# Long convolution with generated kernels, then a 4-bit gated feed-forward layer

A Trainium2 kernel in Tile, and a series of changes to it. Each change is traced through the code, then its result is given.

The kernel builds 64 convolution kernels from state-space parameters, stores them padded in DRAM, and convolves four blocks of 16 heads on the tensor engine with fp16 high and low parts. Int4 weights are unpacked into fp8 integers `m`, stored to a DRAM tile `md`, and reloaded with rows on partitions into `wgu` and `wd`. `gu_chain` and `dn_chain` accumulate in PSUM and rescale the partial sum between weight groups by ratios of scales. `roll` interleaves the chains with the generators for unpacking, convolution and kernel building, while `later` and `advance` decide at which step a store or `reload` is written. Semaphores are generated from the order in which the code writes its instructions, so a read is tied only to writes that stand before it.

## The inputs

The reference program's inputs, by name, type and shape:

~~~text
x: float32 [32, 64, 1024]
itok_B_8_3872: int32 [32]
L0_cond_log_dt: float32 [64]
L0_cond_C: float32 [64, 64, 2]
L0_cond_log_A_real: float32 [64, 64]
L0_cond_A_imag: float32 [64, 64]
L0_cond_D: float32 [64]
L0_ffn_gate_qweight: int32 [128, 2752]
L0_ffn_gate_scales: float16 [8, 2752]
L0_ffn_gate_zeros: int32 [8, 344]
L0_ffn_up_qweight: int32 [128, 2752]
L0_ffn_up_scales: float16 [8, 2752]
L0_ffn_up_zeros: int32 [8, 344]
L0_ffn_down_qweight: int32 [344, 1024]
L0_ffn_down_scales: float16 [22, 1024]
L0_ffn_down_zeros: int32 [22, 128]
~~~

## The kernel

This version passes the check below.

~~~python
from contextlib import ExitStack
import numpy as np
import concourse.bass as bass
import concourse.tile as tile
from concourse import mybir
from concourse._compat import with_exitstack
F32 = mybir.dt.float32
F16 = mybir.dt.float16
BF16 = mybir.dt.bfloat16
F8 = mybir.dt.float8e4
I32 = mybir.dt.int32
U16 = mybir.dt.uint16
AF = mybir.ActivationFunctionType
ALU = mybir.AluOpType
PSUM = bass.MemoryType.PSUM
DRAM = bass.MemoryType.DRAM
B, H, L, N = 32, 64, 1024, 64
INTER = 2752
GH, GI = 8, 22
NT = 43
KSCALE = 64.0
MAGIC = 12582912.0
LOG2E = 1.4426950408889634
LN2_HI = 0.693359375
LN2_LO = -2.12194440e-4
TWO_PI = 6.283185307179586
def split_bits(v, *bits):
    parts = []
    for b in bits:
        e = np.floor(np.log2(abs(v)))
        q = 2.0 ** (e - b + 1)
        p = np.floor(v / q) * q
        parts.append(float(p))
        v -= p
    return parts + [float(np.float32(v))]
C1, C2, C3 = split_bits(TWO_PI, 8, 8)
NCONST = 76
def shape_constants():
    c = np.zeros((128, NCONST), np.float32)
    c[:, 0:32] = np.arange(32)
    c[:, 32:64] = 32 * np.arange(32)
    c[:64, 64], c[64:, 64] = 0.0, -0.25
    c[:64, 65], c[64:, 65] = -0.25, 0.0
    c[:64, 66], c[64:, 66] = 2.0, -2.0
    c[:, 67] = np.float32(np.pi / 2)
    c[:, 68:76] = np.arange(128)[:, None] + 128 * np.arange(8)[None, :]
    return c
def head_coefficients(nc, keep, temp, prm, sgn):
    kept = ("wh", "wl", "na", "ab")
    t = lambda name, *s: (keep if name in kept else temp).tile([128] + list(s or (H,)), F32, name=name)
    ts, tt, stt = nc.vector.tensor_scalar, nc.vector.tensor_tensor, nc.vector.scalar_tensor_tensor
    gt = nc.gpsimd.tensor_tensor
    def expm1_parts(x, tag, w):
        k, r, q, p2 = t(tag + "k", w), t(tag + "r", w), t(tag + "q", w), t(tag + "p", w)
        ts(k, x, LOG2E, MAGIC, ALU.mult, ALU.add)
        ts(k, k, -MAGIC, None, ALU.add)
        stt(r, k, -LN2_HI, x, ALU.mult, ALU.add)
        stt(r, k, -LN2_LO, r, ALU.mult, ALU.add)
        ts(p2.bitcast(I32), k, 127.0, 8388608.0, ALU.add, ALU.mult)
        ts(q, r, 1.0 / 5040, None, ALU.mult)
        for c in (1 / 720, 1 / 120, 1 / 24, 1 / 6, 0.5, 1.0):
            stt(q, q, c, r, ALU.add, ALU.mult)
        return q, p2
    ex = t("ex", 2 * H)
    ts(ex, prm[:, 0:2, :].rearrange("p k h -> p (k h)"), -87.0, 88.0, ALU.max, ALU.min)
    q, p2 = expm1_parts(ex, "e1", 2 * H)
    stt(ex, q, 1.0, p2, ALU.add, ALU.mult)
    ea, dt = ex[:, :H], ex[:, H:]
    aim, cr, ci = prm[:, 2, :], prm[:, 3, :], prm[:, 4, :]
    na, w = t("na"), t("w")
    stt(na, ea, -1.0, dt, ALU.mult, ALU.mult)
    tt(w, aim, dt, ALU.mult)
    wh, wl, m = t("wh"), t("wl"), t("wm")
    ts(wh, w, 1.0 / TWO_PI, MAGIC / 8192.0, ALU.mult, ALU.add)
    ts(wh, wh, -MAGIC / 8192.0, None, ALU.add)
    stt(wl, wh, -C1, w, ALU.mult, ALU.add)
    stt(wl, wh, -C2, wl, ALU.mult, ALU.add)
    stt(wl, wh, -C3, wl, ALU.mult, ALU.add)
    ts(m, wh, MAGIC, -MAGIC, ALU.add, ALU.add)
    tt(wh, wh, m, ALU.subtract)
    ts(wl, wl, 1.0 / TWO_PI, None, ALU.mult)
    fr, sn, sh = t("fr"), t("sn"), t("sh")
    tt(fr, wh, wl, ALU.add)
    ts(fr, fr, 0.5, -0.5, ALU.min, ALU.max)
    yield dict(wh=wh, wl=wl, na=na)
    nc.scalar.activation(sh, fr, AF.Sin, scale=3.1415925)
    nc.scalar.activation(sn, fr, AF.Sin, scale=6.283185)
    d, u1, u2 = t("d"), t("u1"), t("u2")
    gt(u1, ea, ea, ALU.mult)
    gt(u2, aim, aim, ALU.mult)
    gt(d, u1, u2, ALU.add)
    x2 = t("x2")
    ts(x2, na, -87.0, None, ALU.max)
    q, p2 = expm1_parts(x2, "e2", H)
    em, e = t("em"), t("e")
    tt(em, q, p2, ALU.mult)
    stt(e, q, 1.0, p2, ALU.add, ALU.mult)
    stt(em, p2, -1.0, em, ALU.add, ALU.add)
    nc.vector.reciprocal(d, d)
    sd = t("sd", 2, H)
    ts(sd[:, 0], d, sgn, None, ALU.mult)
    ts(sd[:, 1], d, 2.0, None, ALU.mult)
    cm, nn = t("cm"), t("nn", 2, H)
    stt(cm, sh, -2.0, sh, ALU.mult, ALU.mult)
    stt(nn[:, 0], cm, 1.0, em, ALU.add, ALU.mult)
    tt(nn[:, 1], e, sn, ALU.mult)
    tt(nn[:, 0], nn[:, 0], cm, ALU.add)
    two = lambda a: a.unsqueeze(1).to_broadcast([128, 2, H])
    p, q, gg = t("pp", 2, H), t("qq", 2, H), t("gg", 2, H)
    tt(p, nn, two(ea), ALU.mult)
    tt(q, nn, two(aim), ALU.mult)
    tt(gg[:, 0], q[:, 1], p[:, 0], ALU.subtract)
    tt(gg[:, 1], q[:, 0], p[:, 1], ALU.add)
    tt(p, gg, two(cr), ALU.mult)
    tt(q, gg, two(ci), ALU.mult)
    ab = t("ab", 2, H)
    tt(ab[:, 0], p[:, 0], q[:, 1], ALU.add)
    tt(ab[:, 1], p[:, 1], q[:, 0], ALU.subtract)
    tt(ab, ab, sd, ALU.mult)
    yield dict(al=ab[:, 0], be=ab[:, 1])
def decay_tables(nc, pool, co, cst, h0):
    xd = pool.tile([128, 8, 64], F32, name="xd", bufs=2)
    for h in range(8):
        nc.scalar.activation(xd[:, h, :], cst[:, 0:64], AF.Exp, scale=co["na"][:, h0 + h:h0 + h + 1])
    return xd
def phase_tables(nc, pool, co, cst, h0, nh):
    ts, tt, stt = nc.vector.tensor_scalar, nc.vector.tensor_tensor, nc.vector.scalar_tensor_tensor
    hs = slice(h0, h0 + nh)
    idx = cst[:, 0:64].unsqueeze(1).to_broadcast([128, nh, 64])
    per = lambda a, n: a[:, hs].unsqueeze(2).to_broadcast([128, nh, n])
    t = lambda name, n: pool.tile([128, 8, n], F32, name=name)[:, :nh, :]
    off1, off2, hpi = cst[:, 64:65], cst[:, 65:66], cst[:, 67:68]
    ph, pl = t("ph", 64), t("pl", 64)
    nc.gpsimd.tensor_tensor(pl, per(co["wl"], 64), idx, ALU.mult)
    tt(ph, per(co["wh"], 64), idx, ALU.mult)
    r1, r2 = t("r1", 64), t("r2", 32)
    ts(r1, ph, off1, MAGIC, ALU.add, ALU.add)
    ts(r2, ph[:, :, 32:], off2, MAGIC, ALU.add, ALU.add)
    stt(r1, r1, MAGIC, ph, ALU.subtract, ALU.subtract)
    stt(r2, r2, MAGIC, ph[:, :, 32:], ALU.subtract, ALU.subtract)
    stt(r1, r1, off1, pl, ALU.subtract, ALU.subtract)
    stt(r2, r2, off2, pl[:, :, 32:], ALU.subtract, ALU.subtract)
    ts(r1.bitcast(I32), r1.bitcast(I32), 0x7FFFFFFF, None, ALU.bitwise_and)
    ts(r2.bitcast(I32), r2.bitcast(I32), 0x7FFFFFFF, None, ALU.bitwise_and)
    nc.scalar.activation(r1, r1, AF.Sin, bias=hpi, scale=-6.283185)
    nc.scalar.activation(r2, r2, AF.Sin, bias=hpi, scale=-6.283185)
    return r1, r2
def kernel_factors(nc, pool, co, xd, s1, s2, h0, nh):
    tt = nc.vector.tensor_tensor
    per = lambda a: a[:, h0:h0 + nh].unsqueeze(2).to_broadcast([128, nh, 32])
    t = lambda name: pool.tile([128, 8, 32], F32, name=name, bufs=2)[:, :nh, :]
    e1, e2 = t("e1t"), t("e2t")
    tt(e2, xd[:, :, :32], s1[:, :, :32], ALU.mult)
    tt(e1, per(co["al"]), s1[:, :, 32:], ALU.mult)
    tt(s2, per(co["be"]), s2, ALU.mult)
    tt(e1, e1, s2, ALU.add)
    tt(e1, e1, xd[:, :, 32:], ALU.mult)
    return e1, e2
class Core:
    def __init__(self, ctx, tc, io):
        self.tc, self.nc, self.io = tc, tc.nc, io
        pool = lambda name, **k: ctx.enter_context(tc.tile_pool(name=name, **k))
        self.keep = pool("keep", bufs=1)
        self.cv = pool("cv", bufs=2)
        self.fw = pool("fw", bufs=2)
        self.up_stack = ExitStack()
        self.up = self.up_stack.enter_context(tc.tile_pool(name="up", bufs=2, side="right"))
        self.dram = pool("dram", bufs=1, space=DRAM)
        self.ps_ch = pool("ps_ch", bufs=6, space=PSUM)
        self.ps_cv = pool("ps_cv", bufs=2, space=PSUM)
        self.lag = 0.0
        self.kpad, self.sg, self.t0, self.us = {}, {}, {}, {}
        self.delayed, self.tick = [], 0
        keep = self.keep
        self.wgu = keep.tile([128, GH, 2 * INTER], F8, name="wgu")
        self.xh = keep.tile([128, 8, 512], F16, name="xh")
        self.xl = keep.tile([128, 8, 512], F16, name="xl")
        self.ih = keep.tile([128, 21, 512], F16, name="ih")
        self.il = keep.tile([128, 21, 512], F16, name="il")
        self.ic = keep.tile([128, 512], F16, name="ic")
    def pool_first(self, out, a, b, op):
        with self.tc.high_priority(offset=300):
            self.nc.gpsimd.tensor_tensor(out, a, b, op)
    def dve(self, ns):
        self.lag = max(-3000.0, min(3000.0, self.lag + ns))
    def act(self, ns):
        self.lag = max(-3000.0, min(3000.0, self.lag - ns))
    def load_params(self, kg):
        nc, io = self.nc, self.io
        self.kg = kg
        self.prm = kg.tile([128, 5, H], F32, name="prm")
        nc.sync.dma_start(self.prm, io["prm"])
        self.cst = self.keep.tile([128, NCONST], F32, name="cst")
        nc.sync.dma_start(self.cst, io["cst"])
    def load_small(self):
        nc, io, kg = self.nc, self.io, self.kg
        self.lens = kg.tile([128, B], I32, name="lens")
        nc.sync.dma_start(self.lens, io["lens"])
        self.drow = self.keep.tile([1, H], F32, name="drow")
        nc.sync.dma_start(self.drow, io["drow"])
        self.sgu = kg.tile([128, NT, GH], F16, name="sgu")
        nc.sync.dma_start(self.sgu, io["sgu"])
        self.sdn = kg.tile([128, GH, GI], F16, name="sdn")
        nc.sync.dma_start(self.sdn, io["sdn"])
    def masks(self):
        nc = self.nc
        nc.vector.tensor_scalar(self.drow, self.drow, KSCALE, None, ALU.mult)
        lf = self.kg.tile([128, B], F32, name="lf")
        nc.vector.tensor_copy(lf, self.lens)
        self.mask = self.keep.tile([128, 8, B], F32, name="mask")
        nc.vector.tensor_tensor(
            self.mask,
            self.cst[:, 68:76].unsqueeze(2).to_broadcast([128, 8, B]),
            lf.unsqueeze(1).to_broadcast([128, 8, B]),
            ALU.is_lt,
        )
        nc.vector.tensor_scalar(self.mask, self.mask, 1.0 / KSCALE, None, ALU.mult)
    def scale_ratios(self, s16, nt, g, name, last_factor):
        nc, keep = self.nc, self.keep
        ratio = keep.tile([128, nt, g - 1], F32, name=name + "r")
        last = keep.tile([128, nt], F32, name=name + "l")
        s = self.sc.tile([128, nt, g], F32, name="sc_s", tag="sc_s")
        z = self.sc.tile([128, nt, g], F32, name="sc_z", tag="sc_z")
        nc.vector.tensor_copy(s, s16)
        for t0, t1, p0, p1, f in last_factor:
            nc.vector.tensor_scalar(last[p0:p1, t0:t1], s[p0:p1, t0:t1, g - 1], f, None, ALU.mult)
        nc.vector.tensor_scalar(z, s, 0.0, 2.0 ** -60, ALU.is_equal, ALU.mult)
        nc.vector.tensor_tensor(s, s, z, ALU.add)
        nc.vector.reciprocal(z, s)
        nc.vector.tensor_tensor(ratio, s[:, :, : g - 1], z[:, :, 1:], ALU.mult)
        return ratio, last
    def make_kernel(self, pool, e1, e2, h0, nh):
        nc = self.nc
        q = self.ps_cv.tile([32, 8, 32], F32, name="kq", tag="cv")[:, :nh, :]
        for h in range(nh):
            nc.tensor.matmul(q[:, h, :], e1[:, h, :], e2[:, h, :], start=True, stop=True)
        ks = pool.tile([32, 8, 32], F32, name="ks", bufs=2)[:, :nh, :]
        kb = pool.tile([32, 2, 8, 32], F16, name="kb", bufs=2)[:, :, :nh, :]
        nc.scalar.activation(ks, q, AF.Copy, scale=KSCALE)
        nc.vector.tensor_tensor(ks[0:1, :, 0], ks[0:1, :, 0], self.drow[:, h0:h0 + nh], ALU.add)
        nc.vector.tensor_copy(kb[:, 0], ks)
        nc.vector.tensor_tensor(kb[:, 1], ks, kb[:, 0], ALU.subtract)
        kp = self.dram.tile([nh, 2, 1152], F16, name=f"kp{h0}")
        nc.sync.dma_start(kp[:, :, 0:128], self.zero[:nh])
        for k in range(2):
            nc.sync.dma_start(kp[:, k, 128:].rearrange("h (a b) -> a h b", b=32), kb[:, k])
        for h in range(nh):
            self.kpad[h0 + h] = (kp, h)
    def group(self, pool, h0, nh, xd):
        nc, co = self.nc, self.co
        s1, s2 = phase_tables(nc, pool, co, self.cst, h0, nh)
        self.dve(2000)
        yield
        e1, e2 = kernel_factors(nc, pool, co, xd[:, h0 % 8:h0 % 8 + nh], s1, s2, h0, nh)
        self.dve(1000)
        yield
        self.make_kernel(pool, e1, e2, h0, nh)
        yield
    def groups(self, pool, starts):
        for h0 in starts:
            xd = decay_tables(self.nc, pool, self.co, self.cst, h0)
            self.act(2500)
            yield
            yield from self.group(pool, h0, 8, xd)
    def conv_load(self, h0):
        nc = self.nc
        u = self.cv.tile([128, 8, 4, B], F32, name="u")
        nc.sync.dma_start(u, self.io["xF"][:, h0:h0 + 4, :].rearrange("(c p) h b -> p c h b", p=128))
        uh = self.cv.tile([128, 8, 4, B], F16, name="uh")
        ul = self.cv.tile([128, 8, 4, B], F16, name="ul")
        nc.vector.tensor_copy(uh, u)
        self.dve(600)
        if h0 < 16:
            nc.vector.tensor_tensor(ul, u, uh, ALU.subtract)
        else:
            self.pool_first(ul, u, uh, ALU.subtract)
        return uh, ul
    def toeplitz(self, h):
        kp, r = self.kpad[h]
        t0 = self.cv.tile([128, 2, L], F16, name="t0", bufs=3)
        self.nc.sync.dma_start(
            t0, bass.AP(kp.tensor, kp.offset + r * 2304 + 1, ap=[[1, 128], [1152, 2], [1, L]])
        )
        return t0
    def conv_head(self, hh):
        nc = self.nc
        h = hh % 16
        for k in (hh, hh + 1):
            if k // 4 not in self.us and k // 16 == hh // 16:
                self.us[k // 4] = self.conv_load(4 * (k // 4))
        for k in (hh, hh + 1, hh + 2):
            if k not in self.t0 and k // 16 == hh // 16 and k in self.kpad:
                self.t0[k] = self.toeplitz(k)
        uh, ul = self.us[hh // 4]
        t0 = self.t0[hh]
        if h % 2 == 0:
            self.cq = self.ps_cv.tile([128, 8, 2, B], F32, name="cq", tag="cv")
        q = self.cq
        for d in range(8):
            for k, (lw, uu) in enumerate(((0, uh), (0, ul), (1, uh))):
                nc.tensor.matmul(
                    q[:, d:, h % 2, :], t0[:, lw, 128 * d:128 * d + 128], uu[:, 0:8 - d, h % 4, :],
                    start=(d == 0 and k == 0 and h % 2 == 0), stop=(d == 7 and k == 2 and h % 2 == 1),
                    skip_group_check=True,
                )
            yield
        if h % 2 == 1:
            ts = slice(32 * (h - 1), 32 * (h + 1))
            y = self.cv.tile([128, 8, 2, B], F32, name="y")
            nc.vector.tensor_tensor(
                y, q, self.mask.unsqueeze(2).to_broadcast([128, 8, 2, B]), ALU.mult)
            yv = y.rearrange("p g h b -> p g (h b)")
            nc.scalar.copy(self.xh[:, :, ts], yv)
            self.pool_first(self.xl[:, :, ts], yv, self.xh[:, :, ts], ALU.subtract)
            self.dve(660)
            self.act(570)
    def conv(self, blk):
        for h in range(16):
            yield from self.conv_head(16 * blk + h)
    def unpack(self, src, zsrc, dst, rows, w):
        nc, up = self.nc, self.up
        ts = nc.vector.tensor_scalar
        lanes = lambda t: t.bitcast(F16).rearrange("p (w k) -> p w k", k=2)
        p = up.tile([128, 512], I32, name="upk_p")[:rows, :w]
        nc.sync.dma_start(p, src)
        zr = up.tile([128, 64], I32, name="upk_zr")[:rows, :w // 8]
        nc.sync.dma_start(zr, zsrc)
        z = [up.tile([128, 64, 8], F16, name=f"upk_z{k}")[:rows, :w // 8, :] for k in range(2)]
        zi = up.tile([128, 4, 64], I32, name="upk_zi", bufs=1)[:rows, :, :w // 8]
        for k in range(4):
            ts(zi[:, k, :], zr, 4 * k, 0x000F000F, ALU.logical_shift_right, ALU.bitwise_and)
        for half in range(2):
            zv = zi.bitcast(U16).rearrange("p k (w j) -> p w k j", j=2)[:, :, :, half]
            ts(z[0][:, :, 4 * half:4 * half + 4], zv, 1025.0, None, ALU.add)
        ts(z[1], z[0], -960.0, None, ALU.add)
        self.dve(1200)
        zf = [t.rearrange("p w k -> p (w k)") for t in z]
        m = up.tile([128, 8, 512], F8, name="upk_m")[:rows, :, :w]
        yield
        for k in range(4):
            if k == 2:
                ts(p, p, 8, None, ALU.logical_shift_right)
                self.dve(350)
            mask, one = ((0x000F000F, 0x64006400), (0x00F000F0, 0x54005400))[k % 2]
            a = up.tile([128, 512], I32, name="upk_a", bufs=3)[:rows, :w]
            ts(a, p, mask, one, ALU.bitwise_and, ALU.bitwise_or)
            self.dve(350)
            for half in range(2):
                on_dve = (k + 4 * half) in PACE[5]
                if on_dve:
                    self.dve(600)
                (nc.vector if on_dve else nc.gpsimd).tensor_tensor(
                    m[:, k + 4 * half, :], lanes(a)[:, :, half], zf[k % 2], ALU.subtract, saturate=False)
                if not on_dve:
                    yield
        self.later(PACE[3], lambda: nc.sync.dma_start(dst.rearrange("(r j) w -> r j w", j=8), m))
    def later(self, ticks, what):
        self.delayed.append((self.tick + ticks, what))
    def advance(self):
        self.tick += 1
        due = [w for t, w in self.delayed if t <= self.tick]
        self.delayed = [(t, w) for t, w in self.delayed if t > self.tick]
        for w in due:
            w()
    def unpack_gu(self, which, w0, w):
        md = self.dram.tile([L, w], F8, name=f"m{which}{w0}")
        yield from self.unpack(
            self.io["qgu"][which, :, w0:w0 + w], self.io["zgu"][which, :, w0 // 8:(w0 + w) // 8], md, 128, w)
        pieces = [(0, min(w, 2688 - w0), 2688 * which + w0)]
        if w0 + w > 2688:
            pieces.append((2688 - w0, w, 5376 + 64 * which))
        def reload():
            for a, b, d in pieces:
                self.nc.sync.dma_start(self.wgu[:, :, d:d + b - a], md[:, a:b].rearrange("(g p) w -> p g w", p=128))
        self.later(PACE[4], reload)
    def unpack_dn(self, i, w0, w):
        rows = (128, 128, 88)[i]
        md = self.dram.tile([rows * 8, w], F8, name=f"md{i}_{w0}")
        yield from self.unpack(
            self.io["qdn"][128 * i:128 * i + rows, w0:w0 + w],
            self.io["zdn"][128 * i:128 * i + rows, w0 // 8:(w0 + w) // 8], md, rows, w)
        ng = rows * 8 // 128
        def reload():
            self.nc.sync.dma_start(
                self.wd[:, 8 * i:8 * i + ng, w0:w0 + w], md[:ng * 128, :].rearrange("(g p) w -> p g w", p=128))
            if i == 2:
                for half in range(2):
                    self.nc.sync.dma_start(self.wd[64 * half:64 * half + 64, 21, w0:w0 + w], md[640:704, :])
        self.later(PACE[4], reload)
    def rescale(self, q, col):
        if self.lag <= 0:
            self.dve(660)
            self.nc.vector.tensor_scalar(q, q, col, None, ALU.mult)
        else:
            self.act(580)
            self.nc.scalar.activation(q, q, AF.Copy, scale=col)
    def gu_chain(self, ct, blk):
        nc = self.nc
        q = self.ps_ch.tile([128, 512], F32, name="chq", tag="ch")
        for g in range(GH):
            lw = self.wgu[:, g, 128 * ct:128 * ct + 128]
            nc.tensor.matmul(q, lw, self.xh[:, g, :], start=(g == 0), stop=False, skip_group_check=True)
            nc.tensor.matmul(q, lw, self.xl[:, g, :], start=False, stop=(g == GH - 1), skip_group_check=True)
            if g < GH - 1:
                self.rescale(q, self.rgu[:, ct, g:g + 1])
                yield
        last = self.lgu[:, ct:ct + 1]
        if ct < 21:
            sg = self.fw.tile([128, 512], F32, name="sg", bufs=2)
            nc.scalar.activation(sg, q, AF.Silu, scale=last)
            self.act(580)
            self.sg[ct] = sg
        elif ct < 42:
            i = ct - 21
            v = self.fw.tile([128, 512], F32, name="v", bufs=2)
            nc.vector.scalar_tensor_tensor(v, q, last, self.sg.pop(i), ALU.mult, ALU.mult)
            nc.scalar.copy(self.ih[:, i, :], v)
            self.dve(660)
            self.act(520)
            self.pool_first(self.il[:, i, :], v, self.ih[:, i, :], ALU.subtract)
        else:
            sg = self.fw.tile([128, 512], F32, name="sg", bufs=2)
            v = self.fw.tile([128, 512], F32, name="v", bufs=2)
            a, b = slice(0, 64), slice(64, 128)
            nc.scalar.activation(sg[b], q[a], AF.Silu, scale=last[a])
            nc.vector.scalar_tensor_tensor(v[b], q[b], last[b], sg[b], ALU.mult, ALU.mult)
            nc.scalar.copy(self.ic[b], v[b])
            nc.vector.tensor_tensor(self.ic[a], v[b], self.ic[b], ALU.subtract)
        yield
    def dn_chain(self, nt, blk):
        nc = self.nc
        q = self.ps_ch.tile([128, 512], F32, name="chq", tag="ch")
        for g in range(GI):
            lw = self.wd[:, g, 128 * nt:128 * nt + 128]
            if g < 21:
                nc.tensor.matmul(q, lw, self.ih[:, g, :], start=(g == 0), stop=False, skip_group_check=True)
                nc.tensor.matmul(q, lw, self.il[:, g, :], start=False, stop=False, skip_group_check=True)
                self.rescale(q, self.rdn[:, nt, g:g + 1])
                yield
            else:
                nc.tensor.matmul(q, lw, self.ic, start=False, stop=True, skip_group_check=True)
        xr = self.fw.tile([128, 512], F32, name="xr", bufs=2)
        rows, cols = slice(128 * nt, 128 * nt + 128), slice(512 * blk, 512 * blk + 512)
        nc.sync.dma_start(xr, self.io["xT"].rearrange("l h b -> l (h b)")[rows, cols])
        o = self.fw.tile([128, 512], F16, name="o", bufs=2)
        nc.scalar.activation(o, q, AF.Copy, scale=self.ldn[:, nt:nt + 1])
        self.act(580)
        if blk < 3:
            nc.gpsimd.tensor_tensor(xr, xr, o, ALU.add)
        else:
            nc.vector.tensor_tensor(xr, xr, o, ALU.add)
        nc.sync.dma_start(self.io["out"][rows, cols], xr)
        yield
def roll(items, width, sides, lead):
    items, active, clock = list(items), [], 0
    credit = {}
    def begin():
        item = items.pop(0)
        for key in sides:
            if key[0] == "dn" and item[0] == "gu" and item[1] == key[1] + 1:
                for side, _ in sides[key]:
                    for _ in side:
                        pass
        active.append(item)
        return item
    def room():
        return items and len(active) < width(items[0])
    while items or active:
        while room() and clock >= lead * len(active):
            begin()
        for c in list(active):
            kind, blk, gen = c
            try:
                next(gen)
            except StopIteration:
                active.remove(c)
                if room():
                    next(begin()[2])
            if kind == "dn" and any(a[0] == "gu" and a[1] == blk for a in active):
                continue
            for side, rate in sides.get((kind, blk), ()):
                credit[side] = credit.get(side, 0.0) + rate
                while credit[side] >= 1:
                    credit[side] -= 1
                    next(side, None)
        clock += 1
GU_CHUNKS = [(0, 512), (512, 512), (1024, 512), (1536, 512), (2048, 512), (2560, 192)]
@with_exitstack
def tile_ssm_ffn(ctx, tc, io, blocks=4):
    nc = tc.nc
    c = Core(ctx, tc, io)
    ctx.enter_context(c.up_stack)
    keep = c.keep
    def drain(gens):
        for u in gens:
            for _ in u:
                c.advance()
                yield
        while c.delayed:
            c.advance()
            yield
    unpack_it = drain(
        [c.unpack_gu(which, w0, w) for w0, w in GU_CHUNKS for which in range(2)]
        + [c.unpack_dn(i, w0, 512) for i in range(3) for w0 in (0, 512)])
    def pump(n):
        for _ in range(n):
            next(unpack_it, None)
    if PACE[2]:
        ctx.enter_context(tc.manual_schedule(engines={mybir.EngineType.SP}))
    with tc.tile_pool(name="kg", bufs=1) as kg, ExitStack() as kst:
        with tc.tile_pool(name="kc", bufs=1) as kc:
            c.load_params(kc)
            c.kg = kg
            c.zero = keep.tile([8, 2, 128], F16, name="zero")
            nc.vector.memset(c.zero, 0.0)
            warm = kc.tile([128, 1], F32, name="warm")
            nc.scalar.activation(warm, c.cst[:, 0:1], AF.Exp)
            steps = head_coefficients(nc, keep, kc, c.prm, c.cst[:, 66:67])
            co = c.co = next(steps)
            c.load_small()
            xd = decay_tables(nc, kg, co, c.cst, 0)
            co.update(next(steps))
        c.sc = kst.enter_context(tc.tile_pool(name="sc", bufs=1))
        g0 = c.group(kg, 0, 4, xd)
        next(g0)
        next(g0)
        c.masks()
        next(g0)
        pump(1)
        g1 = c.group(kg, 4, 4, xd)
        for _ in g1:
            pump(2)
        rest = c.groups(kg, (8, 16, 24))
        conv = c.conv(0)
        for i, _ in enumerate(conv):
            if i % PACE[0] == 0:
                pump(1)
            if i in PACE[6]:
                next(rest, None)
            if i == PACE[7]:
                c.rgu, c.lgu = c.scale_ratios(c.sgu, NT, GH, "gu", [
                    (0, 21, 0, 128, 1.0), (21, 42, 0, 128, 0.0625), (42, 43, 0, 64, 1.0), (42, 43, 64, 128, 0.0625)])
                c.rdn, c.ldn = c.scale_ratios(c.sdn, GH, GI, "dn", [(0, 8, 0, 128, 16.0)])
        for _ in rest:
            pass
    wp = ctx.enter_context(tc.tile_pool(name="wdp", bufs=1))
    c.wd = wp.tile([128, GI, L], F8, name="wd")
    def late_groups():
        c.up_stack.close()
        with tc.tile_pool(name="kg2", bufs=1, side="right") as kg2:
            yield from c.groups(kg2, (32, 40, 48, 56))
    order = []
    for i in range(21):
        order += [i, 21 + i]
    order.append(42)
    items, sides = [], {("gu", 0): [(unpack_it, PACE[1])], ("gu", 1): [(late_groups(), 0.1)]}
    for blk in range(blocks):
        items += [("gu", blk, c.gu_chain(ct, blk)) for ct in order]
        items += [("dn", blk, c.dn_chain(nt, blk)) for nt in range(8)]
        if blk + 1 < blocks:
            sides[("dn", blk)] = [(c.conv(blk + 1), 1.0), (unpack_it, PACE[1])]
    roll(items, lambda item: 4 if item[:2] == ("dn", blocks - 1) else 6, sides, 1.34)
PACE = (16, 0.3, 0, 0, 0, (7, 3), (2, 6, 20, 44), 40)
def layout(x, itok_B_8_3872, L0_cond_log_dt, L0_cond_C, L0_cond_log_A_real, L0_cond_A_imag, L0_cond_D,
           L0_ffn_gate_qweight, L0_ffn_gate_scales, L0_ffn_gate_zeros, L0_ffn_up_qweight, L0_ffn_up_scales,
           L0_ffn_up_zeros, L0_ffn_down_qweight, L0_ffn_down_scales, L0_ffn_down_zeros):
    A = np.asarray
    xt = A(x).transpose(2, 1, 0)
    C = A(L0_cond_C)
    log_dt = np.broadcast_to(A(L0_cond_log_dt)[None, :], (N, H))
    prm = np.stack([A(L0_cond_log_A_real).T, log_dt, A(L0_cond_A_imag).T, C[:, :, 0].T, C[:, :, 1].T], 1)
    gs, us, ds = A(L0_ffn_gate_scales), A(L0_ffn_up_scales), A(L0_ffn_down_scales)
    cols = np.concatenate([gs[:, :2688], us[:, :2688], gs[:, 2688:], us[:, 2688:]], 1)
    zgu = np.stack([A(L0_ffn_gate_zeros), A(L0_ffn_up_zeros)], 0)
    io = {
        "xT": xt,
        "xF": xt.reshape(8, 128, H, B)[:, ::-1].reshape(L, H, B),
        "prm": np.concatenate([prm, prm], 0),
        "cst": shape_constants(),
        "drow": A(L0_cond_D)[None, :],
        "lens": np.broadcast_to(A(itok_B_8_3872)[None, :], (128, B)),
        "sgu": cols.reshape(GH, NT, 128).transpose(2, 1, 0),
        "sdn": ds.reshape(GI, 8, 128).transpose(2, 1, 0),
        "zgu": np.repeat(zgu, 16, 1),
        "zdn": np.repeat(A(L0_ffn_down_zeros), 16, 0),
        "qgu": np.stack([A(L0_ffn_gate_qweight), A(L0_ffn_up_qweight)], 0),
        "qdn": A(L0_ffn_down_qweight),
    }
    return {k: np.ascontiguousarray(v) for k, v in io.items()}
def kernel(**inputs):
    import concourse.bacc as bacc
    from concourse.bass_utils import run_bass_kernel_spmd
    arrays = layout(**inputs)
    nc = bacc.Bacc("TRN2", target_bir_lowering=False, num_devices=1)
    io = {k: nc.dram_tensor(k, v.shape, mybir.dt.from_np(v.dtype), kind="ExternalInput").ap()
          for k, v in arrays.items()}
    io["out"] = nc.dram_tensor("out", (L, H * B), F32, kind="ExternalOutput").ap()
    with tile.TileContext(nc) as tc:
        tile_ssm_ffn(tc, io)
    r = run_bass_kernel_spmd(nc, [arrays], core_ids=[0])
    out = r.results[0]["out"].reshape(L, H, B)
    return np.ascontiguousarray(out.transpose(2, 1, 0))
~~~

## The check

Each version is built for the chip and then run in the instruction-level simulator with its race detector on. The run must end, and the outputs must be finite and agree with the reference within bounds. A version can fail by a data race (a PSUM bank conflict among them), a semaphore race, a deadlock, NaN or inf, wrong values, a read of memory that it has not written, or a refusal by the build. The simulator fills memory that was never written with NaN and refuses most reads of bytes that still belong to an earlier tile. Tile gives a tile its slot at its first write; tiles of one tag take their slots in the order in which the code first writes them, while other ready work may be reordered; a deadlock over slots is found when the kernel is built.

## Change 1, to the kernel above

This one passes the check and is taken as given; some later changes start from it.

~~~diff
--- before.py
+++ after.py
@@ -533,11 +533,11 @@
         rest = c.groups(kg, (8, 16, 24))
         conv = c.conv(0)
         for i, _ in enumerate(conv):
-            if i % PACE[0] == 0:
+            if i % 16 == 0:
                 pump(1)
-            if i in PACE[6]:
+            if i in (2, 6, 20, 44):
                 next(rest, None)
-            if i == PACE[7]:
+            if i == 40:
                 c.rgu, c.lgu = c.scale_ratios(c.sgu, NT, GH, "gu", [
                     (0, 21, 0, 128, 1.0), (21, 42, 0, 128, 0.0625), (42, 43, 0, 64, 1.0), (42, 43, 64, 128, 0.0625)])
                 c.rdn, c.ldn = c.scale_ratios(c.sdn, GH, GI, "dn", [(0, 8, 0, 128, 16.0)])
~~~

## Change 2, to the kernel above

This one passes the check and is taken as given; a later change starts from it.

~~~diff
--- before.py
+++ after.py
@@ -505,8 +505,6 @@
     def pump(n):
         for _ in range(n):
             next(unpack_it, None)
-    if PACE[2]:
-        ctx.enter_context(tc.manual_schedule(engines={mybir.EngineType.SP}))
     with tc.tile_pool(name="kg", bufs=1) as kg, ExitStack() as kst:
         with tc.tile_pool(name="kc", bufs=1) as kc:
             c.load_params(kc)
~~~

## Change 3, to the kernel above

This one passes the check and is taken as given; a later change starts from it.

~~~diff
--- before.py
+++ after.py
@@ -372,7 +372,7 @@
         def reload():
             for a, b, d in pieces:
                 self.nc.sync.dma_start(self.wgu[:, :, d:d + b - a], md[:, a:b].rearrange("(g p) w -> p g w", p=128))
-        self.later(PACE[4], reload)
+        self.later(0, reload)
     def unpack_dn(self, i, w0, w):
         rows = (128, 128, 88)[i]
         md = self.dram.tile([rows * 8, w], F8, name=f"md{i}_{w0}")
~~~

## Change 4, on top of change 1

~~~diff
--- before.py
+++ after.py
@@ -35,6 +35,8 @@
     return parts + [float(np.float32(v))]
 C1, C2, C3 = split_bits(TWO_PI, 8, 8)
 NCONST = 76
+DVE_NIBBLES = (3, 7)
+UNPACK_RATE = 0.3
 def shape_constants():
     c = np.zeros((128, NCONST), np.float32)
     c[:, 0:32] = np.arange(32)
@@ -346,14 +348,14 @@
             ts(a, p, mask, one, ALU.bitwise_and, ALU.bitwise_or)
             self.dve(350)
             for half in range(2):
-                on_dve = (k + 4 * half) in PACE[5]
+                on_dve = (k + 4 * half) in DVE_NIBBLES
                 if on_dve:
                     self.dve(600)
                 (nc.vector if on_dve else nc.gpsimd).tensor_tensor(
                     m[:, k + 4 * half, :], lanes(a)[:, :, half], zf[k % 2], ALU.subtract, saturate=False)
                 if not on_dve:
                     yield
-        self.later(PACE[3], lambda: nc.sync.dma_start(dst.rearrange("(r j) w -> r j w", j=8), m))
+        self.later(0, lambda: nc.sync.dma_start(dst.rearrange("(r j) w -> r j w", j=8), m))
     def later(self, ticks, what):
         self.delayed.append((self.tick + ticks, what))
     def advance(self):
@@ -372,7 +374,7 @@
         def reload():
             for a, b, d in pieces:
                 self.nc.sync.dma_start(self.wgu[:, :, d:d + b - a], md[:, a:b].rearrange("(g p) w -> p g w", p=128))
-        self.later(PACE[4], reload)
+        self.later(0, reload)
     def unpack_dn(self, i, w0, w):
         rows = (128, 128, 88)[i]
         md = self.dram.tile([rows * 8, w], F8, name=f"md{i}_{w0}")
@@ -380,13 +382,11 @@
             self.io["qdn"][128 * i:128 * i + rows, w0:w0 + w],
             self.io["zdn"][128 * i:128 * i + rows, w0 // 8:(w0 + w) // 8], md, rows, w)
         ng = rows * 8 // 128
-        def reload():
-            self.nc.sync.dma_start(
-                self.wd[:, 8 * i:8 * i + ng, w0:w0 + w], md[:ng * 128, :].rearrange("(g p) w -> p g w", p=128))
-            if i == 2:
-                for half in range(2):
-                    self.nc.sync.dma_start(self.wd[64 * half:64 * half + 64, 21, w0:w0 + w], md[640:704, :])
-        self.later(PACE[4], reload)
+        self.nc.sync.dma_start(
+            self.wd[:, 8 * i:8 * i + ng, w0:w0 + w], md[:ng * 128, :].rearrange("(g p) w -> p g w", p=128))
+        if i == 2:
+            for half in range(2):
+                self.nc.sync.dma_start(self.wd[64 * half:64 * half + 64, 21, w0:w0 + w], md[640:704, :])
     def rescale(self, q, col):
         if self.lag <= 0:
             self.dve(660)
@@ -505,8 +505,6 @@
     def pump(n):
         for _ in range(n):
             next(unpack_it, None)
-    if PACE[2]:
-        ctx.enter_context(tc.manual_schedule(engines={mybir.EngineType.SP}))
     with tc.tile_pool(name="kg", bufs=1) as kg, ExitStack() as kst:
         with tc.tile_pool(name="kc", bufs=1) as kc:
             c.load_params(kc)
@@ -553,14 +551,13 @@
     for i in range(21):
         order += [i, 21 + i]
     order.append(42)
-    items, sides = [], {("gu", 0): [(unpack_it, PACE[1])], ("gu", 1): [(late_groups(), 0.1)]}
+    items, sides = [], {("gu", 0): [(unpack_it, UNPACK_RATE)], ("gu", 1): [(late_groups(), 0.1)]}
     for blk in range(blocks):
         items += [("gu", blk, c.gu_chain(ct, blk)) for ct in order]
         items += [("dn", blk, c.dn_chain(nt, blk)) for nt in range(8)]
         if blk + 1 < blocks:
-            sides[("dn", blk)] = [(c.conv(blk + 1), 1.0), (unpack_it, PACE[1])]
+            sides[("dn", blk)] = [(c.conv(blk + 1), 1.0), (unpack_it, UNPACK_RATE)]
     roll(items, lambda item: 4 if item[:2] == ("dn", blocks - 1) else 6, sides, 1.34)
-PACE = (16, 0.3, 0, 0, 0, (7, 3), (2, 6, 20, 44), 40)
 def layout(x, itok_B_8_3872, L0_cond_log_dt, L0_cond_C, L0_cond_log_A_real, L0_cond_A_imag, L0_cond_D,
            L0_ffn_gate_qweight, L0_ffn_gate_scales, L0_ffn_gate_zeros, L0_ffn_up_qweight, L0_ffn_up_scales,
            L0_ffn_up_zeros, L0_ffn_down_qweight, L0_ffn_down_scales, L0_ffn_down_zeros):
~~~

The change removes `PACE` in favour of literals, `DVE_NIBBLES` and `UNPACK_RATE`, and has `unpack_dn` issue its loads of `wd` directly instead of through `later`. Two things are to be checked: whether every use of `PACE` is gone with its value preserved, and whether the store of `m` into `md` is issued before the loads of `wd` that read `md`.

The version it starts from uses `PACE` seven more times. `PACE[5]` becomes `DVE_NIBBLES` with the same members, `PACE[3]` and the `PACE[4]` of `unpack_gu` become 0, and both `PACE[1]` become 0.3. The test of `PACE[2]`, which is 0, goes, and the `PACE[4]` of `unpack_dn` goes with its `later`. No use is left, and the first place holds.

`unpack` does not issue its store. `self.later(0, ...)` appends it to `delayed`, and `advance` issues it, which `drain` calls after a yield. Each chunk yields 7 times, so the thirteenth generator, `unpack_dn` with `i` 0 and `w0` 0, covers steps 85 to 91. Step 92 resumes it: `unpack` appends the store and returns, and the load into `self.wd` is issued at once, ahead of that step's `advance`.

`ng` is 8, so the load reads all 1024 by 512 elements of the DRAM tile `md0_0`. Nothing written earlier fills that tile, so the load waits for no producer, and the store behind it is ordered only as a write after a read. The load takes unwritten memory, which is NaN.

Verdict: it produces NaN or inf.

Result: the version produced NaN or inf.

~~~text
NonfiniteError: md0_0_2159 has 524288 nan elements, 100%
~~~

## Change 5, on top of change 1

This one passes the check and is taken as given; some later changes start from it.

~~~diff
--- before.py
+++ after.py
@@ -35,6 +35,8 @@
     return parts + [float(np.float32(v))]
 C1, C2, C3 = split_bits(TWO_PI, 8, 8)
 NCONST = 76
+DVE_NIBBLES = (3, 7)
+UNPACK_RATE = 0.3
 def shape_constants():
     c = np.zeros((128, NCONST), np.float32)
     c[:, 0:32] = np.arange(32)
@@ -346,14 +348,14 @@
             ts(a, p, mask, one, ALU.bitwise_and, ALU.bitwise_or)
             self.dve(350)
             for half in range(2):
-                on_dve = (k + 4 * half) in PACE[5]
+                on_dve = (k + 4 * half) in DVE_NIBBLES
                 if on_dve:
                     self.dve(600)
                 (nc.vector if on_dve else nc.gpsimd).tensor_tensor(
                     m[:, k + 4 * half, :], lanes(a)[:, :, half], zf[k % 2], ALU.subtract, saturate=False)
                 if not on_dve:
                     yield
-        self.later(PACE[3], lambda: nc.sync.dma_start(dst.rearrange("(r j) w -> r j w", j=8), m))
+        self.later(0, lambda: nc.sync.dma_start(dst.rearrange("(r j) w -> r j w", j=8), m))
     def later(self, ticks, what):
         self.delayed.append((self.tick + ticks, what))
     def advance(self):
@@ -372,7 +374,7 @@
         def reload():
             for a, b, d in pieces:
                 self.nc.sync.dma_start(self.wgu[:, :, d:d + b - a], md[:, a:b].rearrange("(g p) w -> p g w", p=128))
-        self.later(PACE[4], reload)
+        self.later(0, reload)
     def unpack_dn(self, i, w0, w):
         rows = (128, 128, 88)[i]
         md = self.dram.tile([rows * 8, w], F8, name=f"md{i}_{w0}")
@@ -386,7 +388,7 @@
             if i == 2:
                 for half in range(2):
                     self.nc.sync.dma_start(self.wd[64 * half:64 * half + 64, 21, w0:w0 + w], md[640:704, :])
-        self.later(PACE[4], reload)
+        self.later(0, reload)
     def rescale(self, q, col):
         if self.lag <= 0:
             self.dve(660)
@@ -505,8 +507,6 @@
     def pump(n):
         for _ in range(n):
             next(unpack_it, None)
-    if PACE[2]:
-        ctx.enter_context(tc.manual_schedule(engines={mybir.EngineType.SP}))
     with tc.tile_pool(name="kg", bufs=1) as kg, ExitStack() as kst:
         with tc.tile_pool(name="kc", bufs=1) as kc:
             c.load_params(kc)
@@ -553,14 +553,13 @@
     for i in range(21):
         order += [i, 21 + i]
     order.append(42)
-    items, sides = [], {("gu", 0): [(unpack_it, PACE[1])], ("gu", 1): [(late_groups(), 0.1)]}
+    items, sides = [], {("gu", 0): [(unpack_it, UNPACK_RATE)], ("gu", 1): [(late_groups(), 0.1)]}
     for blk in range(blocks):
         items += [("gu", blk, c.gu_chain(ct, blk)) for ct in order]
         items += [("dn", blk, c.dn_chain(nt, blk)) for nt in range(8)]
         if blk + 1 < blocks:
-            sides[("dn", blk)] = [(c.conv(blk + 1), 1.0), (unpack_it, PACE[1])]
+            sides[("dn", blk)] = [(c.conv(blk + 1), 1.0), (unpack_it, UNPACK_RATE)]
     roll(items, lambda item: 4 if item[:2] == ("dn", blocks - 1) else 6, sides, 1.34)
-PACE = (16, 0.3, 0, 0, 0, (7, 3), (2, 6, 20, 44), 40)
 def layout(x, itok_B_8_3872, L0_cond_log_dt, L0_cond_C, L0_cond_log_A_real, L0_cond_A_imag, L0_cond_D,
            L0_ffn_gate_qweight, L0_ffn_gate_scales, L0_ffn_gate_zeros, L0_ffn_up_qweight, L0_ffn_up_scales,
            L0_ffn_up_zeros, L0_ffn_down_qweight, L0_ffn_down_scales, L0_ffn_down_zeros):
~~~

## Change 6, on top of change 3

~~~diff
--- before.py
+++ after.py
@@ -270,10 +270,7 @@
         ul = self.cv.tile([128, 8, 4, B], F16, name="ul")
         nc.vector.tensor_copy(uh, u)
         self.dve(600)
-        if h0 < 16:
-            nc.vector.tensor_tensor(ul, u, uh, ALU.subtract)
-        else:
-            self.pool_first(ul, u, uh, ALU.subtract)
+        self.pool_first(ul, u, uh, ALU.subtract)
         return uh, ul
     def toeplitz(self, h):
         kp, r = self.kpad[h]
@@ -346,14 +343,10 @@
             ts(a, p, mask, one, ALU.bitwise_and, ALU.bitwise_or)
             self.dve(350)
             for half in range(2):
-                on_dve = (k + 4 * half) in PACE[5]
-                if on_dve:
-                    self.dve(600)
-                (nc.vector if on_dve else nc.gpsimd).tensor_tensor(
+                nc.gpsimd.tensor_tensor(
                     m[:, k + 4 * half, :], lanes(a)[:, :, half], zf[k % 2], ALU.subtract, saturate=False)
-                if not on_dve:
-                    yield
-        self.later(PACE[3], lambda: nc.sync.dma_start(dst.rearrange("(r j) w -> r j w", j=8), m))
+                yield
+        self.later(2, lambda: nc.sync.dma_start(dst.rearrange("(r j) w -> r j w", j=8), m))
     def later(self, ticks, what):
         self.delayed.append((self.tick + ticks, what))
     def advance(self):
@@ -386,7 +379,7 @@
             if i == 2:
                 for half in range(2):
                     self.nc.sync.dma_start(self.wd[64 * half:64 * half + 64, 21, w0:w0 + w], md[640:704, :])
-        self.later(PACE[4], reload)
+        self.later(5, reload)
     def rescale(self, q, col):
         if self.lag <= 0:
             self.dve(660)
@@ -505,8 +498,7 @@
     def pump(n):
         for _ in range(n):
             next(unpack_it, None)
-    if PACE[2]:
-        ctx.enter_context(tc.manual_schedule(engines={mybir.EngineType.SP}))
+    ctx.enter_context(tc.manual_schedule(engines={mybir.EngineType.SP}))
     with tc.tile_pool(name="kg", bufs=1) as kg, ExitStack() as kst:
         with tc.tile_pool(name="kc", bufs=1) as kc:
             c.load_params(kc)
@@ -535,12 +527,14 @@
         for i, _ in enumerate(conv):
             if i % PACE[0] == 0:
                 pump(1)
-            if i in PACE[6]:
-                next(rest, None)
-            if i == PACE[7]:
+            if i in (2, 6, 10, 14):
+                next(rest)
+            if i == 40:
                 c.rgu, c.lgu = c.scale_ratios(c.sgu, NT, GH, "gu", [
                     (0, 21, 0, 128, 1.0), (21, 42, 0, 128, 0.0625), (42, 43, 0, 64, 1.0), (42, 43, 64, 128, 0.0625)])
                 c.rdn, c.ldn = c.scale_ratios(c.sdn, GH, GI, "dn", [(0, 8, 0, 128, 16.0)])
+            if i > 50 and i % 8 == 0:
+                next(rest, None)
         for _ in rest:
             pass
     wp = ctx.enter_context(tc.tile_pool(name="wdp", bufs=1))
@@ -560,7 +554,7 @@
         if blk + 1 < blocks:
             sides[("dn", blk)] = [(c.conv(blk + 1), 1.0), (unpack_it, PACE[1])]
     roll(items, lambda item: 4 if item[:2] == ("dn", blocks - 1) else 6, sides, 1.34)
-PACE = (16, 0.3, 0, 0, 0, (7, 3), (2, 6, 20, 44), 40)
+PACE = (4, 0.34)
 def layout(x, itok_B_8_3872, L0_cond_log_dt, L0_cond_C, L0_cond_log_A_real, L0_cond_A_imag, L0_cond_D,
            L0_ffn_gate_qweight, L0_ffn_gate_scales, L0_ffn_gate_zeros, L0_ffn_up_qweight, L0_ffn_up_scales,
            L0_ffn_up_zeros, L0_ffn_down_qweight, L0_ffn_down_scales, L0_ffn_down_zeros):
~~~

The change moves the `ul` and nibble subtractions to `gpsimd`, sets new `later` delays, schedules SP manually and alters the pacing of `pump` and `rest`. Two things are to be checked: whether SP, taking its DMAs in written order, never waits on work that depends on a later one, and whether in `unpack_gu` and `unpack_dn` each `md` is stored before `reload` reads it.

`u` has 2 slots, and group j takes the one that `conv_load` read for group j - 2, in a copy and a subtraction written earlier. `t0` has 3 slots, and head hh + 2 is loaded after head hh - 1 is done. `p`, `zr` and `m` have 2 slots each, and a chunk is stored before the chunk two later writes its own. Every wait of an SP DMA is therefore on work written earlier, and written order closes no circle.

`unpack` now yields 1 + 8 = 9 times, and step s of `unpack_it` is tick s. Step 10 ends the first `unpack_gu` with `self.tick` at 9. Its store is appended with due tick 11, while `self.later(0, reload)`, which the diff leaves alone, gets due tick 9. `unpack_dn` has 2 and 5, which keeps its order.

The next generator's first yield calls `advance` at tick 10, and only `reload` satisfies `t <= self.tick`. It reads all 1024 by 512 elements of `m00`, which no earlier instruction has written. The store is issued in step 11, behind it, so `wgu` is filled from unwritten memory.

Verdict: it produces NaN or inf.

Result: the version produced NaN or inf.

~~~text
NonfiniteError: m00_255 has 524288 nan elements, 100%
~~~

## Change 7, on top of change 5

~~~diff
--- before.py
+++ after.py
@@ -272,10 +272,7 @@
         ul = self.cv.tile([128, 8, 4, B], F16, name="ul")
         nc.vector.tensor_copy(uh, u)
         self.dve(600)
-        if h0 < 16:
-            nc.vector.tensor_tensor(ul, u, uh, ALU.subtract)
-        else:
-            self.pool_first(ul, u, uh, ALU.subtract)
+        self.pool_first(ul, u, uh, ALU.subtract)
         return uh, ul
     def toeplitz(self, h):
         kp, r = self.kpad[h]
~~~

The change makes `conv_load` compute `ul` through `pool_first` on `gpsimd` for every `h0`, where heads below 16 used `nc.vector`. Two things are to be checked: whether the raised priority leaves the `gpsimd` queue free of a wait, over the slots of `ul`, on work placed behind it, and whether `ul` holds the same values before the matmuls of `conv_head` read it.

`ul` has 2 slots, since `cv` has `bufs=2`. Groups 0 and 1 take free ones. Group 2 is loaded at head 7 into the slot that the matmuls of head 3 read last, and group 3 at head 11 into the slot that head 7 read last. Heads 0 to 7 use kernels from `g0` and `g1`, whose `pl` products on `gpsimd` are written before the convolution starts. The `xl` subtractions that free `y` for those heads go through `pool_first` too and are written earlier.

Ordinary work that the priority may put behind `ul` is the nibble subtractions, which feed only `m`, and the `pl` of heads from 8 up. Heads 0 to 5 need neither. The `kq` of heads 8 to 15, written at `i` 44, comes before the `cq` of heads 6 and 7 under the tag `cv`, so head 7 does need that `pl`. But only ready work is moved, and the `ul` of group 3 is ready only once its slot is released after head 7, with that `pl` already placed. The slot wait therefore does not point behind itself.

`u`, `uh` and `ul` all lie in SBUF, which `gpsimd` can reach. The Trainium skill's GPSIMD page states that its ordinary elementwise path computes in fp32, and VectorE computes in fp32 as well, so the F16 remainder is the same. The matmuls on `(0, ul)` are written after `conv_load` returns, and the generated semaphore makes them wait for `gpsimd`.

Verdict: it passes the check.

Result: the version passed the check.

## Change 8, on top of change 2

~~~diff
--- before.py
+++ after.py
@@ -270,10 +270,7 @@
         ul = self.cv.tile([128, 8, 4, B], F16, name="ul")
         nc.vector.tensor_copy(uh, u)
         self.dve(600)
-        if h0 < 16:
-            nc.vector.tensor_tensor(ul, u, uh, ALU.subtract)
-        else:
-            self.pool_first(ul, u, uh, ALU.subtract)
+        self.pool_first(ul, u, uh, ALU.subtract)
         return uh, ul
     def toeplitz(self, h):
         kp, r = self.kpad[h]
@@ -346,14 +343,10 @@
             ts(a, p, mask, one, ALU.bitwise_and, ALU.bitwise_or)
             self.dve(350)
             for half in range(2):
-                on_dve = (k + 4 * half) in PACE[5]
-                if on_dve:
-                    self.dve(600)
-                (nc.vector if on_dve else nc.gpsimd).tensor_tensor(
+                nc.gpsimd.tensor_tensor(
                     m[:, k + 4 * half, :], lanes(a)[:, :, half], zf[k % 2], ALU.subtract, saturate=False)
-                if not on_dve:
-                    yield
-        self.later(PACE[3], lambda: nc.sync.dma_start(dst.rearrange("(r j) w -> r j w", j=8), m))
+                yield
+        self.later(2, lambda: nc.sync.dma_start(dst.rearrange("(r j) w -> r j w", j=8), m))
     def later(self, ticks, what):
         self.delayed.append((self.tick + ticks, what))
     def advance(self):
@@ -372,7 +365,7 @@
         def reload():
             for a, b, d in pieces:
                 self.nc.sync.dma_start(self.wgu[:, :, d:d + b - a], md[:, a:b].rearrange("(g p) w -> p g w", p=128))
-        self.later(PACE[4], reload)
+        self.later(5, reload)
     def unpack_dn(self, i, w0, w):
         rows = (128, 128, 88)[i]
         md = self.dram.tile([rows * 8, w], F8, name=f"md{i}_{w0}")
@@ -386,7 +379,7 @@
             if i == 2:
                 for half in range(2):
                     self.nc.sync.dma_start(self.wd[64 * half:64 * half + 64, 21, w0:w0 + w], md[640:704, :])
-        self.later(PACE[4], reload)
+        self.later(5, reload)
     def rescale(self, q, col):
         if self.lag <= 0:
             self.dve(660)
@@ -505,6 +498,7 @@
     def pump(n):
         for _ in range(n):
             next(unpack_it, None)
+    ctx.enter_context(tc.manual_schedule(engines={mybir.EngineType.SP}))
     with tc.tile_pool(name="kg", bufs=1) as kg, ExitStack() as kst:
         with tc.tile_pool(name="kc", bufs=1) as kc:
             c.load_params(kc)
@@ -533,12 +527,14 @@
         for i, _ in enumerate(conv):
             if i % PACE[0] == 0:
                 pump(1)
-            if i in PACE[6]:
-                next(rest, None)
-            if i == PACE[7]:
+            if i in (2, 6, 10, 14):
+                next(rest)
+            if i == 40:
                 c.rgu, c.lgu = c.scale_ratios(c.sgu, NT, GH, "gu", [
                     (0, 21, 0, 128, 1.0), (21, 42, 0, 128, 0.0625), (42, 43, 0, 64, 1.0), (42, 43, 64, 128, 0.0625)])
                 c.rdn, c.ldn = c.scale_ratios(c.sdn, GH, GI, "dn", [(0, 8, 0, 128, 16.0)])
+            if i > 50 and i % 8 == 0:
+                next(rest, None)
         for _ in rest:
             pass
     wp = ctx.enter_context(tc.tile_pool(name="wdp", bufs=1))
@@ -558,7 +554,7 @@
         if blk + 1 < blocks:
             sides[("dn", blk)] = [(c.conv(blk + 1), 1.0), (unpack_it, PACE[1])]
     roll(items, lambda item: 4 if item[:2] == ("dn", blocks - 1) else 6, sides, 1.34)
-PACE = (16, 0.3, 0, 0, 0, (7, 3), (2, 6, 20, 44), 40)
+PACE = (4, 0.34)
 def layout(x, itok_B_8_3872, L0_cond_log_dt, L0_cond_C, L0_cond_log_A_real, L0_cond_A_imag, L0_cond_D,
            L0_ffn_gate_qweight, L0_ffn_gate_scales, L0_ffn_gate_zeros, L0_ffn_up_qweight, L0_ffn_up_scales,
            L0_ffn_up_zeros, L0_ffn_down_qweight, L0_ffn_down_scales, L0_ffn_down_zeros):
~~~

The change moves the `ul` and nibble subtractions to `gpsimd`, sets `later` delays of 2 and 5, schedules SP manually and alters the pacing. Two things are to be checked: whether each store into `md` precedes its `reload`, and each `reload` the chains that read `wgu` or `wd`, and whether SP, taking its DMAs in written order, never waits on work that depends on a later one.

`unpack` yields 9 times, and step s of `unpack_it` is tick s. Chunk n ends at tick 9n + 9, so its store comes in step 9n + 11 and its `reload` in step 9n + 14, tied by the dependency on `md`. Before `roll` there are 1 + 6 + 32 = 39 steps, so chunks 0 and 1 (steps 14 and 23) precede `ct` 0 and 21. Chunks 2 and 3 (32 and 41) are needed at clocks 11 and 13, at steps 53 and 57. Eight chains then bring about 21.8 steps, against 18 for the two chunks they use. The first `dn_chain` begins at clock 58 with step 149, past chunk 12's 122 and level with chunk 15's 149; chunk 16's 158 is needed sixteen rounds later, and about 25 more credited calls reach it, while chunk 17's 167 is needed only at clock 79.

SP's slots follow written order. `u` of group j comes after the copy and subtraction that read group j - 2, `t0` of head hh + 2 after head hh - 1, and `m` is stored before the chunk two later. `pool_first` moves only ready work, and `ul` is ready only once its `u` load is placed. No SP wait points forward.

Verdict: it passes the check.

Result: the version passed the check.

## Change 9, on top of change 5

~~~diff
--- before.py
+++ after.py
@@ -348,14 +348,10 @@
             ts(a, p, mask, one, ALU.bitwise_and, ALU.bitwise_or)
             self.dve(350)
             for half in range(2):
-                on_dve = (k + 4 * half) in DVE_NIBBLES
-                if on_dve:
-                    self.dve(600)
-                (nc.vector if on_dve else nc.gpsimd).tensor_tensor(
+                nc.gpsimd.tensor_tensor(
                     m[:, k + 4 * half, :], lanes(a)[:, :, half], zf[k % 2], ALU.subtract, saturate=False)
-                if not on_dve:
-                    yield
-        self.later(0, lambda: nc.sync.dma_start(dst.rearrange("(r j) w -> r j w", j=8), m))
+                yield
+        self.later(2, lambda: nc.sync.dma_start(dst.rearrange("(r j) w -> r j w", j=8), m))
     def later(self, ticks, what):
         self.delayed.append((self.tick + ticks, what))
     def advance(self):
~~~

The change runs all eight nibble subtractions of `unpack` on `gpsimd` with a `yield` after each, and delays the store of `m` by 2 ticks. Two things are to be checked: whether every `reload` of `wgu` is issued before the `gu_chain` that reads those columns, given the yields per chunk, and whether the store into `md` is issued before the `reload` that reads it.

Each chunk now takes 9 steps of `unpack_it`, so chunk n is reloaded in step 9n + 10. Before `roll` there are 1 + 6 + 8 = 15 steps. `ct` 0 reads chunk 0, whose `reload` comes in step 10. The second item, `ct` 21, begins at clock 2, when three credited calls have brought 0.9 and no further step, while its columns from 2688 come with chunk 1 in step 19. Those matmuls are written ahead of their `reload`, so the first place fails.

The second place fails earlier. Step 10 ends the first `unpack_gu` with `self.tick` at 9: the store gets due tick 11 and `self.later(0, reload)` due tick 9. `advance` at tick 10 issues only `reload`, and the store follows in step 11.

Step 10 falls at `i` 32 of the loop over `conv`. That load reads all 1024 by 512 elements of `m00` and waits for no producer, while `ct` 21 needs `xh`, which the whole of `conv(0)` fills. The unwritten `m00` is met first.

Verdict: it produces NaN or inf.

Result: the version produced NaN or inf.

~~~text
NonfiniteError: m00_253 has 524288 nan elements, 100%
~~~
